# A change to a kernel

A Trainium2 kernel in raw Bass. Each change is traced through the code before it is run; then its result is given, and at the end why.

## The inputs

The reference program's inputs, by name, type and shape:

~~~text
x: float32 [8, 256, 256]
ctx_1024: float32 [8, 256, 256]
mask_BxS2_ff1: float32 [8, 256]
g_xattn: float32 [2]
g_ffn: float32 [2]
L0_ffn_Wg: float32 [256, 16]
L0_ffn_bg: float32 [16]
L0_ffn_W1: float32 [16, 256, 1024]
L0_ffn_b1: float32 [16, 1024]
L0_ffn_W2: float32 [16, 1024, 256]
L0_ffn_b2: float32 [16, 256]
L1_xattn_wq: float32 [256, 256]
L1_xattn_wk: float32 [256, 256]
L1_xattn_wv: float32 [256, 256]
L1_xattn_ln_gamma: float32 [256]
L1_xattn_ln_beta: float32 [256]
L1_xattn_dense_w: float32 [256, 256]
L1_xattn_dense_b: float32 [256]
L1_ffn_rn_g: float32 [256]
L1_ffn_rn_b: float32 [256]
L1_ffn_router_w: float32 [8, 256]
L1_ffn_router_b: float32 [8]
L1_ffn_ln_g: float32 [8, 256]
L1_ffn_ln_b: float32 [8, 256]
L1_ffn_w1: float32 [8, 256, 1024]
L1_ffn_b1: float32 [8, 1024]
L1_ffn_w2: float32 [8, 1024, 256]
L1_ffn_b2: float32 [8, 256]
~~~

## The kernel

This version passes the check below. Parts that the changes do not touch are left out, as marked.

~~~python
from contextlib import ExitStack
import numpy as np
import concourse.bass as bass
from concourse import mybir
F32, BF16, I32, U32 = mybir.dt.float32, mybir.dt.bfloat16, mybir.dt.int32, mybir.dt.uint32
ACT = mybir.ActivationFunctionType
ALU = mybir.AluOpType
AX = mybir.AxisListType
P = 128
B, S, D = 8, 256, 256
NT = B * S // P
H, DH = 16, 16
# ... lines 13 to 41 left out
def wait(e, sem, value):
    if not isinstance(value, int):
        e.wait_ge(sem, value)
        if e.engine in TICKS:
            e.sem_inc(TICKS[e.engine], 1)
    elif value > 0:
        e.wait_ge(sem, value)
# ... lines 49 to 57 left out
def attention(nc, top, a, K):
    x_sb, ctx_sb, gates, identf = K["x"], K["ctx"], K["gates"], K["identf"]
    x, ctx_in, g_x, g_f = a["x"], a["ctx_1024"], a["g_xattn"], a["g_ffn"]
    with ExitStack() as ctx:
        sb = lambda n, s, d: ctx.enter_context(nc.sbuf_tensor("a_" + n, s, d))
        ps = lambda n, s, d: ctx.enter_context(nc.psum_tensor(n, s, d))
        sem = top
# ... lines 65 to 80 left out
        ot = sb("ot", [P, S], F32)
# ... lines 82 to 100 left out
        s_s2, s_e, s_pv, s_oe, s_ot, s_n = (sem(n) for n in ("s_s2", "s_e", "s_pv", "s_oe", "s_ot", "s_n"))
        s_xw = sem("s_xw")
        block = ctx.enter_context(nc.Block())
        NX = 4
        @block.sync
        def _(e):
# ... lines 107 to 110 left out
            e.dma_start(gates[:, 0:2], g_x.rearrange("(a n) -> a n", a=1).to_broadcast([P, 2])).then_inc(s_g, 16)
            e.dma_start(gates[:, 4:6], g_f.rearrange("(a n) -> a n", a=1).to_broadcast([P, 2])).then_inc(s_g, 16)
            e.wait_ge(s_x[0], 16)
            def step(n):
# ... lines 115 to 131 left out
                if u.prepared():
                    wait(e, s_s2, (u - 4).times(4, 4))
# ... lines 134 to 147 left out
        def _(e):
# ... lines 149 to 154 left out
            e.memset(x_sb[:, NT:, :], 0.0).then_inc(s_cst, 1)
# ... lines 156 to 183 left out
            def step(n):
# ... lines 185 to 187 left out
                if m.valid():
                    r = m.mod(2)
                    src = nm[:, r].rearrange("p h c -> p c h")
                    wait(e, s_mx, m.times(HU, HU))
                    wait(e, s_mt, (m - 2).times(1, 1))
                    e.tensor_copy(mp[:, r, :, 0, :], src).then_inc(s_mp, 1)
                    wait(e, s_mp, m.times(4, 1))
                    e.tensor_tensor(mres[:], src, mp[:, r, :, 0, :], ALU.subtract).then_inc(s_mp, 1)
# ... lines 196 to 198 left out
                    e.tensor_tensor(mp[:, r, :, 2, :], mres[:], mp[:, r, :, 1, :], ALU.subtract).then_inc(s_mp, 1)
                u = n + 2
                if u.prepared():
# ... lines 202 to 206 left out
                    e.tensor_tensor(pr[:, 4, :], res[:, 0:S], pr[:, 2, :], ALU.subtract).then_inc(s_p3, 1)
                    e.tensor_tensor(pr[:, 1, :], res[:, S:2 * S], pr[:, 3, :], ALU.subtract).then_inc(s_p3, 1)
# ... lines 209 to 218 left out
        def _(e):
            e.wait_ge(s_g, 32)
            e.activation(gates[:, 2:4], gates[:, 0:2], ACT.Tanh).then_inc(s_tg, 1)
            e.activation(gates[:, 6:8], gates[:, 4:6], ACT.Tanh).then_inc(s_tg, 1)
            e.wait_ge(s_rs, 2)
            def normalise(n):
                wait(e, s_tt, (n - 2).times(1, 1))
                for c in range(2):
                    t = n.tile() + c
                    e.activation(qn[:, n.mod(2), c:c + 1, :], x_sb[:, bass.ds(t, 1), P * n.mod(2):P * n.mod(2) + P],
                                 ACT.Identity, bias=nmr[:, bass.ds(t, 1)], scale=rstd[:, bass.ds(t, 1)]).then_inc(s_qn, 1)
            def evac(m, g):
                k = m.times(2, g + 1)
                wait(e, s_pv, k)
                wait(e, s_ot, m.times(2, g))
                e.activation(ot[:], O[:, 0:S], ACT.Copy).then_inc(s_oe, 1)
            def exps(m, u):
                wait(e, s_s2, m.times(4, u + 1))
# ... lines 237 to 239 left out
            def step(n):
# ... lines 241 to 247 left out
                if u.prepared():
# ... lines 249 to 253 left out
                    e.activation(parts[:, u.mod(2), 0:6:5, :], M[:].rearrange("p (s t) -> p s t", s=2),
                                 ACT.Copy).then_inc(s_p1, 1)
                if (n - 1).valid():
# ... lines 257 to 261 left out
                    e.activation(mts[:, w.mod(2)], MT, ACT.Copy).then_inc(s_mte, 1)
# ... lines 263 to 272 left out
        def _(e):
            e.memset(k6[96:KM], 1.0).then_inc(s_ones, 1)
            for t in range(NT):
                if t % 4 == 0:
                    e.wait_ge(s_x[t // 4], 16)
                e.bn_stats(stats[:, t, :], x_sb[:, t, :]).then_inc(s_dv, 1)
            e.wait_ge(s_dv, NT)
            for t in range(NT):
                e.bn_aggr(mv[:, t, :], stats[:, t, :]).then_inc(s_dv, 1)
            e.wait_ge(s_dv, 2 * NT)
            e.wait_ge(s_tg, 2)
            e.tensor_scalar(vare[:], mv[:, :, 1], 1e-5, None, ALU.add).then_inc(s_st, 1)
            e.wait_ge(s_rs, 1)
            e.wait_ge(s_cst, 5)
            e.scalar_tensor_tensor(nmr[:, 0:NT], mv[:, :, 0], -1.0, rstd[:, 0:NT], ALU.mult, ALU.mult).then_inc(s_rs, 1)
            def norm(m, g):
                k = m.times(6, 3 * g)
                tr = O[:, 0:S].rearrange("p (c h w) -> p c h w", c=2, w=32)
                wait(e, s_ot, m.times(2, g + 1))
                e.reciprocal(rz[:], tr[:, :, :, DH]).then_inc(s_xw, 1)
                wait(e, s_xw, m.times(4, 2 * g + 1))
                e.scalar_tensor_tensor(on[:].rearrange("p c (h d) -> p (c h) d", d=DH),
# ... lines 295 to 297 left out
                                       ALU.mult, ALU.mult).then_inc(s_n, 1)
# ... lines 299 to 301 left out
                e.tensor_tensor(xs, xs, on[:], ALU.add).then_inc(s_xw, 1)
# ... lines 303 to 311 left out
            def step(n):
# ... lines 313 to 317 left out
                if u.prepared():
                    wait(e, s_p1, u.times(1, 1))
                    wait(e, s_p3, (u - 1).times(2, 2))
                    e.tensor_tensor(res[:].rearrange("p (s t) -> p s t", s=2), M[:].rearrange("p (s t) -> p s t", s=2),
                                    parts[:, u.mod(2), 0:6:5, :], ALU.subtract).then_inc(s_r1, 1)
# ... lines 323 to 330 left out
        def _(e):
# ... lines 332 to 360 left out
            def pass2(m, u):
# ... lines 362 to 373 left out
                i.then_inc(s_s2, 1)
# ... lines 375 to 384 left out
            def out_transposes(m, g):
                wait(e, s_oe, m.times(2, g + 1))
                for c in range(2):
                    i = e.transpose(O[:, P * c:P * c + P], ot[:, P * c:P * c + P], identf[:])
                i.then_inc(s_ot, 1)
# ... lines 390 to 410 left out
class Chain:
    def __init__(self, e, sem, count=0):
        self.e, self.sem, self.count = e, sem, count
    def __call__(self, ins):
        ins.then_inc(self.sem, 1)
        self.count += 1
        self.e.wait_ge(self.sem, self.count)
FF = 1024
NJ = FF // P
# ... lines 420 to 432 left out
def layer_norm_rows(sem, name, x_sb, out_sb, tmp, rounds=1, eps=1e-5):
# ... lines 434 to 436 left out
    def dve(e):
        def shift(k):
            sl = slice(GT * (k % groups), GT * (k % groups) + GT)
            e.wait_ge(s_rs, k + 1)
            e.scalar_tensor_tensor(nmr[:, sl], mv[:, sl, 0], -1.0, rstd[:, sl], ALU.mult, ALU.mult).then_inc(s_nm, 1)
        for r in range(rounds):
            src = out_sb if r else x_sb
            for g in range(groups):
# ... lines 445 to 447 left out
                for t in range(GT * g, GT * g + GT):
                    e.bn_stats(stats[:, t, :], src[:, t, :]).then_inc(s_st, 1)
                e.wait_ge(s_st, GT * (2 * k + 1))
                for t in range(GT * g, GT * g + GT):
                    e.bn_aggr(mv[:, t, :], stats[:, t, :]).then_inc(s_st, 1)
# ... lines 453 to 455 left out
                e.tensor_scalar(vare[:, GT * g:GT * g + GT], mv[:, GT * g:GT * g + GT, 1], eps, None, ALU.add).then_inc(s_var, 1)
# ... lines 457 to 462 left out
    def act(e, r, g):
        e.wait_ge(s_nm, r * groups + g + 1)
        src = out_sb if r else x_sb
# ... lines 466 to 494 left out
def expert_tiles(nc, sem, pre, K, tiles, rows_dram, y_dram, func, cols, affine, load, load_small):
    w1, w2, s_w1, s_w2, ready = K["w1"], K["w2"], K["s_w1"], K["s_w2"], K["w_ready"]
    WR = len(s_w1)
    with ExitStack() as ctx:
        sb = lambda n, s, d: ctx.enter_context(nc.sbuf_tensor(pre + n, s, d))
        ps = lambda n, s, d: ctx.enter_context(nc.psum_tensor(pre + n, s, d))
# ... lines 501 to 524 left out
        with nc.Block() as block:
            @block.sync
            def _(e):
# ... lines 528 to 552 left out
            def _(e):
# ... lines 554 to 590 left out
            def _(e):
                def step(n):
                    r = n.mod(2)
                    wait(e, s_in[n.mod(4)], n.over4(32, 32))
                    wait(e, s_d, (n - 2).times(1, 1))
                    for j in range(NJ):
                        if j % 4 == 0:
                            wait(e, s_hp, n.times(2, j // 4 + 1))
                        i = e.activation(hT[:, r, j, :], HP[r][:, j, :], func, bias=col[:, n.mod(4), j:j + 1])
                        if j % 4 == 3:
                            i.then_inc(s_h, 1)
                each(e, step, 0, tiles - 1)
            @block.vector
            def _(e):
                def evac(n):
# ... lines 606 to 608 left out
                    if affine:
                        for k in range(2):
                            i = e.tensor_scalar(rT[:, r, k, :], T[r][:, P * k:P * k + P], col[:, n.mod(4), NJ + k:NJ + k + 1],
                                                col[:, n.mod(4), NJ + 2 + k:NJ + 3 + k], ALU.mult, ALU.add)
# ... lines 613 to 615 left out
                def out(n):
# ... lines 617 to 620 left out
                    e.tensor_tensor(yo[:, r], Y[r][:, 0:D], b2b[:, n.mod(4)], ALU.add).then_inc(s_y, 1)
# ... lines 622 to 629 left out
            def _(e):
                def step(n):
                    wait(e, s_y, n.times(1, 1))
                    e.dma_start(y_dram[bass.ds(n.times(P), P), :], yo[:, n.mod(2)]).then_inc(s_st[n.mod(2)], 16)
                each(e, step, 0, tiles - 1)
                for r in range(2):
                    e.wait_ge(s_st[r], 16 * ((tiles + 1 - r) // 2))
def gather_rows(nc, sem, pre, y_dram, slots, weights, x_sb, bound, out=None):
    with ExitStack() as ctx:
# ... lines 639 to 642 left out
        with nc.Block() as block:
            @block.gpsimd
            def _(e):
                for t in range(NT):
                    for k in range(n):
                        i = t * n + k
                        if i >= 8:
                            e.wait_ge(s_c, i - 7)
                        e.indirect_dma_start(yg[:, i % 8, :], None, y_dram,
                                             bass.IndirectOffsetOnAxis(ap=slots[k][:, t:t + 1], axis=0),
                                             bounds_check=bound, oob_is_err=False).then_inc(s_g[i % 8], 16)
            @block.vector
            def _(e):
                for t in range(NT):
                    for k in range(n):
                        i = t * n + k
                        e.wait_ge(s_g[i % 8], 16 * (i // 8 + 1))
                        if k:
                            e.wait_ge(s_c, i)
                        e.scalar_tensor_tensor(x_sb[:, t, :], yg[:, i % 8, :], weights[k][:, t:t + 1], x_sb[:, t, :],
                                               ALU.mult, ALU.add).then_inc(s_c, 1)
            if out is not None:
                @block.sync
                def _(e):
                    for t in range(0, NT, 2):
                        e.wait_ge(s_c, (t + 2) * n)
                        e.dma_start(out.rearrange("b (c p) d -> p (b c) d", p=P)[:, t:t + 2, :], x_sb[:, t:t + 2, :]
                                    ).then_inc(s_o, 16)
                    e.wait_ge(s_o, 16 * (NT // 2))
def switch_layer(nc, sem, a, K):
    x_sb, gates = K["x"], K["gates"]
    with ExitStack() as ctx:
        sb = lambda n, s, d: ctx.enter_context(nc.sbuf_tensor("b_" + n, s, d))
# ... lines 676 to 680 left out
        with ExitStack() as c2:
            sb2 = lambda n, s, d: c2.enter_context(nc.sbuf_tensor("b_" + n, s, d))
            ps2 = lambda n, s, d: c2.enter_context(nc.psum_tensor("b_" + n, s, d))
# ... lines 684 to 687 left out
            xT = sb2("xT", [P, 2, 2, P], F32)
# ... lines 689 to 697 left out
            ln_dve, ln_pool, ln_act, s_ln, ln0 = layer_norm_rows(sem, "b_ln", x_sb, xn, K["ln"])
            s_t, s_te, s_l, s_cn, s_ex, s_r2, s_io = (sem("b_" + n) for n in ("t", "te", "l", "cn", "ex", "r2", "io"))
            AT_OH, AT_EX = 6, 7
            with nc.Block() as block:
                @block.sync
                def _(e):
                    e.dma_start(wg[:], a["L0_ffn_Wg"].rearrange("(k p) e -> p k e", p=P)).then_inc(s_par, 16)
                    e.dma_start(bg[:], a["L0_ffn_bg"].rearrange("(o n) -> o n", o=1)).then_inc(s_par, 16)
                    e.dma_start(b1r[:], a["L0_ffn_b1"].rearrange("e (j i) -> (e j) i", i=P)).then_inc(s_par, 16)
                @block.gpsimd
                def _(e):
                    e.iota(iw[:], pattern=[[0, NT], [-1, E0]], base=E0, channel_multiplier=0,
                           allow_small_or_imprecise_dtypes=True).then_inc(s_io, 1)
                    e.iota(tok[:], pattern=[[P, NT]], base=SKIP, channel_multiplier=1,
                           allow_small_or_imprecise_dtypes=True).then_inc(s_io, 1)
                    ln_pool(e)
                    e.wait_ge(s_rt, 1)
                    e.wait_ge(K["s_zero"], K["n_zero"])
                    for t in range(NT):
                        e.indirect_dma_start(K["buf"], bass.IndirectOffsetOnAxis(ap=slot_s[:, t:t + 1], axis=0),
                                             xn[:, t, :], None, bounds_check=E0 * CAP - 1, oob_is_err=False
                                             ).then_inc(s_sc, 16)
                    e.wait_ge(s_sc, 16 * NT)
                @block.tensor
                def _(e):
                    def logits(t):
                        e.wait_ge(s_te, t + 1)
                        for k in range(2):
                            e.matmul(Lv[:, t, :], xT[:, t % 2, k, :], wg[:, k, :], start=(k == 0), stop=False)
                        e.matmul(Lv[:, t, :], K["onesf"][0:1, :], bg[0:1, :], start=False, stop=True).then_inc(s_l, 1)
                    e.wait_ge(s_par, 48)
                    for t in range(NT):
                        e.wait_ge(s_ln, ln0 + t + 1)
# ... lines 731 to 742 left out
                def _(e):
                    for t in range(NT):
                        ln_act(e, t)
                        e.wait_ge(s_t, t + 1)
                        if t >= 2:
                            e.wait_ge(s_l, t - 1)
                        e.activation(xT[:, t % 2].rearrange("p k t -> p (k t)"), T[t % 2][:, 0:2 * P], ACT.Copy
                                     ).then_inc(s_te, 1)
                    e.wait_ge(s_b1, 1)
                    e.activation(b1T[:], T[0][:, 0:P], ACT.Copy).then_inc(s_b1, 1)
                    e.wait_ge(s_r2, AT_EX)
                    e.activation(ex[:], ex[:], ACT.Exp).then_inc(s_ex, 1)
                @block.vector
                def _(e):
# ... lines 757 to 759 left out
                    c = Chain(e, s_r2)
# ... lines 761 to 764 left out
                    c(e.tensor_tensor(ex[:], lg[:], mx.unsqueeze(2).to_broadcast([P, NT, E0]), ALU.subtract))
                    assert c.count == AT_EX
                    e.wait_ge(s_cn, 1)
                    c(e.tensor_tensor(w[:], Cv, oh[:], ALU.mult))
                    c(e.tensor_reduce(pos, w[:], axis=AX.X, op=ALU.add))
                    c(e.tensor_scalar(keep, pos, float(CAP), None, ALU.is_lt))
                    c(e.tensor_scalar(sl, pos, float(CAP - 1), float(E0 * CAP), ALU.min, ALU.add))
                    c(e.scalar_tensor_tensor(sl, wm, -float(CAP), sl, ALU.mult, ALU.add))
                    c(e.tensor_copy(slot_g[:], sl))
                    c(e.tensor_tensor(sl, sl, tok[:], ALU.subtract))
                    c(e.tensor_tensor(sl, sl, keep, ALU.mult))
                    c(e.tensor_tensor(sl, sl, tok[:], ALU.add))
                    e.tensor_copy(slot_s[:], sl).then_inc(s_rt, 1)
                    e.wait_ge(s_ex, 1)
                    c(e.tensor_reduce(se, ex[:], axis=AX.X, op=ALU.add))
                    c(e.reciprocal(g, se))
                    c(e.scalar_tensor_tensor(gk[:], g, gates[:, 6:7], keep, ALU.mult, ALU.mult))
        def load(e, n, dst1, s1, dst2, s2, w1_free, w2_free):
# ... lines 783 to 785 left out
            load_w0(e, a, n, 1, dst2, s2)
        def load_small(e, n, col, s_col, b2, s_b2):
            e.dma_start(col, b1T[:, bass.ds(n.times(NJ), NJ)]).then_inc(s_col, 16)
            e.dma_start(b2, a["L0_ffn_b2"][bass.ds(n.times(1), 1), :].to_broadcast([P, D])).then_inc(s_b2, 16)
        expert_tiles(nc, sem, "e0_", K, E0, K["buf"], K["ybuf"], ACT.Relu, NJ, False, load, load_small)
        gather_rows(nc, sem, "g0_", K["ybuf"], [slot_g], [gk], x_sb, E0 * CAP - 1)
def load_w0(e, a, n, second, dst, s):
    if second:
        src = a["L0_ffn_W2"].rearrange("e (j p) d -> p (e j) d", p=P)[:, bass.ds(n.times(NJ), NJ), :]
    else:
        src = a["L0_ffn_W1"].rearrange("e (k p) f -> p (e k) f", p=P)[:, bass.ds(n.times(2), 2), :]
    e.dma_start(dst, src).then_inc(s, 16)
def linear_attention(nc, sem, a, K):
    x_sb, ctx_sb, gates = K["x"], K["ctx"], K["gates"]
    EPS_K, EPS_LN = 1e-6, 1e-6
    W3 = 3 * D
    HW = P + HU
    with ExitStack() as ctx:
        sb = lambda n, s, d=F32: ctx.enter_context(nc.sbuf_tensor("c_" + n, s, d))
# ... lines 805 to 817 stand in the diff
        mv3 = sb("mv3", [P, 2, 3, 2])
        rs3 = sb("rs3", [P, 2, 3])
        nr3 = sb("nr3", [P, 2, 3])
        headm = sb("headm", [P, HU])
        mask = sb("mask", [P, HW])
        bd = sb("bd", [P, 2, 2, HW])
        qT = sb("qT", [P, 2, 2, P])
        zr = sb("zr", [P, 2, 2, HU])
        att = sb("att", [P, 4, D])
        mixed = sb("mixed", [P, 4, D])
        aT = sb("aT", [P, 2, 2, P])
        dn = sb("dn", [P, 2, D])
        st2 = sb("st2", [P, 2, 6])
        mv2 = sb("mv2", [P, 2, 2])
        rs2 = sb("rs2", [P, 2, 1])
        epsc = sb("epsc", [P, 1])
        flat = nc.dram_tensor("c_flat", [B, H, S, DH], F32, kind="Internal").ap()
        TX = [ps(f"TX{i}", [P, 4, P]) for i in range(2)]
        PQ = [ps(f"PQ{i}", [P, 512]) for i in range(2)]
        PK = [ps(f"PK{i}", [P, 512]) for i in range(2)]
        R = [ps(f"R{i}", [P, 512]) for i in range(2)]
# ... lines 839 to 857 stand in the diff
                c(e.memset(headm[:], 1.0))
                c(e.memset(epsc[:], EPS_LN))
                c(e.affine_select(out=headm[:], in_=headm[:], compare_op=ALU.is_ge, fill=0.0, base=0,
                                  pattern=[[-DH, HU]], channel_multiplier=1))
                c(e.affine_select(out=headm[:], in_=headm[:], compare_op=ALU.is_ge, fill=0.0, base=DH - 1,
                                  pattern=[[DH, HU]], channel_multiplier=-1))
                c(e.tensor_copy(mask[:, 0:P].rearrange("p (h d) -> p h d", d=DH), headm[:].unsqueeze(2).to_broadcast([P, HU, DH])))
                c(e.tensor_copy(mask[:, P:HW], headm[:]))
# ... lines 866 to 893 stand in the diff
                        i = e.transpose(TX[r][:, 2 + k, :], ctx_sb[:, t, P * k:P * k + P], K["identf"][:])
                    i.then_inc(s_t, 1)
                    if t:
                        proj(t - 1)
                proj(NT - 1)
# ... lines 899 to 929 stand in the diff
                    e.wait_ge(s_p, t + 1)
                    for i, src in enumerate((PQ[r][:, 0:D], PK[r][:, 0:D], PK[r][:, D:2 * D])):
                        e.bn_stats(st6[:, r, i, :], src).then_inc(s_bn, 1)
# ... lines 933 to 958 stand in the diff
            LAG = 6
            s_fl = [sem(f"c2_fl{i}") for i in range(2)]
            s_mi = [sem(f"c2_mi{i}") for i in range(4)]
            v_of = lambda t, h: qkv[:, t, 2 * D + (P + 1) * h:2 * D + (P + 1) * (h + 1)]
            @block.tensor
            def _(e):
                def sums(b):
                    wait(e, s_bd, 2 * b)
                    for h in range(2):
                        for c in range(2):
                            i = e.matmul(KVP[h][:, 0:P + 1],
                                         qkv[:, 2 * b + c, D + P * h:D + P * h + P], v_of(2 * b + c, h),
                                         start=(c == 0), stop=(c == 1))
                    i.then_inc(s_kv, 1)
                def turn_q(t):
                    wait(e, s_qe, t)
                    for h in range(2):
                        i = e.transpose(QT[:, h, :], qkv[:, t, P * h:P * h + P], K["identf"][:])
                    i.then_inc(s_qt, 1)
                def attend(t):
                    wait(e, s_qe, t + 1)
                    wait(e, s_bd, 2 * (t // 2) + 2)
                    wait(e, s_an, t)
                    for h in range(2):
                        i = e.matmul(AP_[:, h, :], qT[:, t % 2, h, :], bd[:, (t // 2) % 2, h, :], start=True, stop=True)
                    i.then_inc(s_at, 1)
                def turn_out(t):
                    wait(e, s_mi[t % 4], 16 * (t // 4 + 1))
                    wait(e, s_oe, t)
                    for h in range(2):
                        i = e.transpose(OT[:, h, :], mixed[:, t % 4, P * h:P * h + P], K["identf"][:])
                    i.then_inc(s_ot, 1)
                def dense(t):
# ... lines 992 to 999 stand in the diff
                        sums(t // 2 + 1)
                    if t < NT:
                        turn_q(t)
                    if 0 <= t - 1 < NT:
                        attend(t - 1)
                    if 0 <= t - LAG < NT:
                        turn_out(t - LAG)
                    if 0 <= t - LAG - 1 < NT:
                        dense(t - LAG - 1)
            @block.sync
            def _(e):
                for b in range(B):
                    for t in (2 * b, 2 * b + 1):
                        e.wait_ge(s_an, t + 1)
                        e.dma_start(flat[b, :, P * (t % 2):P * (t % 2) + P, :].rearrange("h n d -> n h d"),
                                    att[:, t % 4, :].rearrange("p (h d) -> p h d", d=DH)).then_inc(s_fl[b % 2], 16)
                    e.wait_ge(s_fl[b % 2], 32 * (b // 2 + 1))
                    for t in (2 * b, 2 * b + 1):
                        wait(e, s_ot, t - 3)
                        e.dma_start(mixed[:, t % 4, :], flat[b].rearrange("h (r i) d -> (h r) (i d)", i=DH)[P * (t % 2):P * (t % 2) + P, :]
                                    ).then_inc(s_mi[t % 4], 16)
            @block.scalar
            def _(e):
                for t in range(NT + LAG + 1):
                    if t < NT:
                        e.wait_ge(s_qt, t + 1)
                        wait(e, s_at, t - 1)
                        e.activation(qT[:, t % 2].rearrange("p k t -> p (k t)"), QT.rearrange("p k t -> p (k t)"), ACT.Copy).then_inc(s_qe, 1)
                    u = t - LAG
                    if 0 <= u < NT:
                        e.wait_ge(s_ot, u + 1)
                        wait(e, s_dd, u - 1)
                        e.activation(aT[:, u % 2].rearrange("p k t -> p (k t)"), OT.rearrange("p k t -> p (k t)"), ACT.Copy).then_inc(s_oe, 1)
                    u = t - LAG - 1
                    if 0 <= u < NT:
                        e.wait_ge(s_d2, 4 * u + 2)
                        e.activation(rs2[:, u % 2], mv2[:, u % 2, 1:2], ACT.Sqrt, bias=epsc[:]).then_inc(s_s2, 1)
            @block.vector
            def _(e):
                def block_diag(b):
                    e.wait_ge(s_kv, b + 1)
                    wait(e, s_at, 2 * (b - 1))
                    for h in range(2):
                        e.tensor_tensor(bd[:, b % 2, h, 0:P], KVP[h][:, 0:P], mask[:, 0:P], ALU.mult)
                        e.tensor_scalar(bd[:, b % 2, h, P:HW], mask[:, P:HW], KVP[h][:, P:P + 1], None, ALU.mult).then_inc(s_bd, 1)
                def divide(t):
                    r = t % 2
                    e.wait_ge(s_at, t + 1)
                    if t >= 4:
                        e.wait_ge(s_fl[(t // 2) % 2], 32 * (t // 4))
                    e.tensor_scalar(zr[:, r], AP_[:, :, P:HW], EPS_K, None, ALU.add).then_inc(s_z, 1)
                    e.wait_ge(s_z, 2 * t + 1)
                    e.reciprocal(zr[:, r], zr[:, r]).then_inc(s_z, 1)
                    e.wait_ge(s_z, 2 * t + 2)
                    for h in range(2):
                        i = e.tensor_tensor(att[:, t % 4, P * h:P * h + P].rearrange("p (h d) -> p h d", d=DH),
# ... lines 1056 to 1093 stand in the diff
    R_B1, R_G, R_B, R_W, R_RG, R_RB, R_END = 0, 64, 80, 96, 112, 114, 116
    with ExitStack() as ctx:
        sb = lambda n, s, d=F32: ctx.enter_context(nc.sbuf_tensor("d_" + n, s, d))
        gk = [sb(f"gk{i}", [P, NT]) for i in range(2)]
        slot = [sb(f"slot{i}", [P, NT], I32) for i in range(2)]
        par = sb("par", [P, E1, N_COL])
        etab = sb("etab", [P, 2, SLOTS], I32)
        s_par, s_rt, s_sc = sem("d_par"), sem("d_rt"), sem("d_sc")
        with ExitStack() as c2:
            sb2 = lambda n, s, d=F32: c2.enter_context(nc.sbuf_tensor("d_" + n, s, d))
            ps2 = lambda n, s, d=F32: c2.enter_context(nc.psum_tensor("d_" + n, s, d))
            z = sb2("z", [P, NT, D])
            raw = sb2("raw", [R_END, P])
            colT = sb2("colT", [P, R_END])
            rb = sb2("rb", [1, E1])
            xT = sb2("xT", [P, 2, 2, P])
# ... lines 1110 to 1122 left out
            ln_dve, ln_pool, ln_act, s_ln, ln0 = layer_norm_rows(sem, "d_ln", x_sb, z, K["ln"], rounds=2)
            s_t, s_te, s_l, s_cn, s_ex, s_r2, s_io, s_cl = (sem("d_" + n) for n in ("t", "te", "l", "cn", "ex", "r2", "io", "cl"))
            AT_BOTH, AT_DIFF = 15, 16
            with nc.Block() as block:
                @block.sync
                def _(e):
                    half = lambda n: a["L1_ffn_" + n].rearrange("e (k i) -> (e k) i", i=P)
                    e.dma_start(raw[R_B1:R_G, :], a["L1_ffn_b1"].rearrange("e (j i) -> (e j) i", i=P)).then_inc(s_par, 16)
                    e.dma_start(raw[R_G:R_B, :], half("ln_g")).then_inc(s_par, 16)
                    e.dma_start(raw[R_B:R_W, :], half("ln_b")).then_inc(s_par, 16)
                    e.dma_start(raw[R_W:R_RG, :], half("router_w")).then_inc(s_par, 16)
                    e.dma_start(raw[R_RG:R_RB, :], a["L1_ffn_rn_g"].rearrange("(k i) -> k i", i=P)).then_inc(s_par, 16)
                    e.dma_start(raw[R_RB:R_END, :], a["L1_ffn_rn_b"].rearrange("(k i) -> k i", i=P)).then_inc(s_par, 16)
                    e.dma_start(rb[:], a["L1_ffn_router_b"].rearrange("(o n) -> o n", o=1)).then_inc(s_par, 16)
                @block.gpsimd
                def _(e):
                    e.iota(iw[:], pattern=[[0, NT], [-1, E1]], base=E1, channel_multiplier=0,
                           allow_small_or_imprecise_dtypes=True).then_inc(s_io, 1)
                    e.iota(sf[:], pattern=[[1, SLOTS], [0, E1]], base=0, channel_multiplier=0,
                           allow_small_or_imprecise_dtypes=True).then_inc(s_io, 1)
                    ln_pool(e)
                    e.wait_ge(s_rt, 2)
                    e.wait_ge(K["s_zero"], K["n_zero"])
                    for t in range(NT):
                        for k in range(2):
                            e.indirect_dma_start(K["zbuf"], bass.IndirectOffsetOnAxis(ap=slot[k][:, t:t + 1], axis=0),
                                                 z[:, t, :], None, bounds_check=SLOTS * P - 1, oob_is_err=False
                                                 ).then_inc(s_sc, 16)
                    e.wait_ge(s_sc, 32 * NT)
                @block.tensor
                def _(e):
                    def logits(t):
                        e.wait_ge(s_te, t + 1)
                        for k in range(2):
                            e.matmul(Lv[:, t, :], xT[:, t % 2, k, :], colT[:, R_W + k:R_RG:2], start=(k == 0), stop=False)
                        e.matmul(Lv[:, t, :], K["onesf"][0:1, :], rb[0:1, :], start=False, stop=True).then_inc(s_l, 1)
# ... lines 1159 to 1161 left out
                    for t in range(NT):
                        e.wait_ge(s_ln, ln0 + t + 1)
# ... lines 1164 to 1175 left out
                def _(e):
                    e.wait_ge(s_cl, 1)
                    e.activation(colT[:], G[:, 0:R_END], ACT.Copy).then_inc(s_cl, 1)
                    e.wait_ge(s_cl, 2)
                    for t in range(NT):
                        ln_act(e, t)
                        e.wait_ge(s_t, t + 1)
                        if t >= 2:
                            e.wait_ge(s_l, t - 1)
                        for k in range(2):
                            i = e.activation(xT[:, t % 2, k, :], T[t % 2][:, P * k:P * k + P], ACT.Identity,
                                             scale=colT[:, R_RG + k:R_RG + k + 1], bias=colT[:, R_RB + k:R_RB + k + 1])
                        i.then_inc(s_te, 1)
                    e.wait_ge(s_r2, AT_DIFF)
                    e.activation(t1[:, 5, :], t1[:, 4, :], ACT.Exp).then_inc(s_ex, 1)
                @block.vector
                def _(e):
# ... lines 1193 to 1198 left out
                    c = Chain(e, s_r2)
# ... lines 1200 to 1204 left out
                    c(e.scalar_tensor_tensor(lg[:], oh[0][:], -3.0e38, lg[:], ALU.mult, ALU.add))
                    first_max(c, e, lg[:], E1, m2, w[:], wm, oh[1][:], iw[:])
                    c(e.tensor_tensor(both[:], oh[0][:], oh[1][:], ALU.add))
                    c(e.memset(one8, 1.0))
                    with nc.allow_low_precision("counts of at most 16"):
                        c(e.tensor_reduce(asum[:], both[:].rearrange("p t e -> p e t"), axis=AX.X, op=ALU.add))
                    assert c.count == AT_BOTH
                    c(e.tensor_tensor(dif, m2, m1, ALU.subtract))
                    assert c.count == AT_DIFF
                    e.wait_ge(s_cn, 1)
                    c(e.tensor_scalar(i8[:, 0, :], G[:, 256:256 + E1], float(P - 1), None, ALU.add))
                    c(e.tensor_scalar(i8[:, 1, :], i8[:, 0, :], 7, None, ALU.logical_shift_right))
                    c(e.tensor_copy(tf, i8[:, 1, :]))
                    c(e.tensor_tensor_scan(endt, one8, tf, 0.0, ALU.mult, ALU.add))
                    c(e.tensor_tensor(base, endt, tf, ALU.subtract))
                    c(e.tensor_scalar(base, base, float(P), None, ALU.mult))
                    c(e.tensor_tensor(cb[:], Cv, base.unsqueeze(1).to_broadcast(sh), ALU.add))
                    for k in range(2):
                        c(e.tensor_tensor(w[:], cb[:], oh[k][:], ALU.mult))
                        c(e.tensor_reduce(s1, w[:], axis=AX.X, op=ALU.add))
                        e.tensor_copy(slot[k][:], s1).then_inc(s_rt, 1)
                        e.wait_ge(s_rt, k + 1)
                    c(e.tensor_tensor(sf[:], sf[:], endt.unsqueeze(1).to_broadcast([P, SLOTS, E1]), ALU.is_ge))
                    c(e.tensor_reduce(es[:, 0, :], sf[:], axis=AX.X, op=ALU.add))
# ... lines 1229 to 1233 left out
                    c(e.tensor_scalar(pp, ed, 1.0, None, ALU.add))
                    c(e.reciprocal(pp, pp))
                    c(e.tensor_scalar(gk[0][:], pp, gates[:, 7:8], None, ALU.mult))
                    c(e.tensor_tensor(gk[1][:], gk[0][:], ed, ALU.mult))
        def entry(e, n, k, top):
            return e.value_load(etab[0:1, k, bass.ds(n.times(1), 1)], min_val=0, max_val=top)
        def load(e, n, dst1, s1, dst2, s2, w1_free, w2_free):
# ... lines 1241 to 1245 left out
            e.dma_start(dst2, a["L1_ffn_w2"].rearrange("e (j p) d -> p (e j) d", p=P)[:, bass.ds(x * NJ, NJ), :], **skip).then_inc(s2, 16)
        def load_small(e, n, col, s_col, b2, s_b2):
            x = entry(e, n, 0, E1 - 1)
            e.dma_start(col, par[:, bass.ds(x, 1), :]).then_inc(s_col, 16)
            e.dma_start(b2, a["L1_ffn_b2"][bass.ds(x, 1), :].to_broadcast([P, D])).then_inc(s_b2, 16)
        expert_tiles(nc, sem, "e1_", K, SLOTS, K["zbuf"], K["yz"], ACT.Gelu, N_COL, True, load, load_small)
        gather_rows(nc, sem, "g1_", K["yz"], slot, gk, x_sb, SLOTS * P - 1, out)
# ... lines 1253 to 1272 left out
def program(nc, a, out):
    with ExitStack() as ctx:
        sb = lambda n, s, d: ctx.enter_context(nc.sbuf_tensor(n, s, d))
        sem = lambda n: ctx.enter_context(nc.semaphore(n))
        K = {"x": sb("x_sb", [P, NT + 2, D], F32), "ctx": sb("ctx_sb", [P, NT + 2, D], F32),
             "gates": sb("gates", [P, 8], F32)}
# ... lines 1279 to 1281 left out
        K["onesf"] = sb("onesf", [1, P], F32)
# ... lines 1283 to 1295 left out
        with nc.Block() as block:
            @block.vector
            def _(e):
                e.memset(zeros[:], 0.0).then_inc(s_init, 1)
                e.memset(K["onesf"][:], 1.0).then_inc(s_init, 1)
                e.memset(K["onesb"][:], 1.0).then_inc(s_init, 1)
                e.memset(K["tri"][:], 1.0).then_inc(s_init, 1)
            @block.gpsimd
            def _(e):
                e.wait_ge(s_init, 4)
                e.affine_select(out=K["tri"][:], in_=K["tri"][:], compare_op=ALU.is_gt, fill=0.0, base=0,
                                pattern=[[1, P]], channel_multiplier=-1).then_inc(s_init, 1)
                e.wait_ge(s_init, 5)
# ... lines 1309 to 1333 left out
~~~

## The check

Each version is built for the chip and then run in the instruction-level simulator with its race detector on. The run must end, and the outputs must be finite and agree with the reference within bounds. A version can fail by a data race, a semaphore race, a deadlock, NaN or inf, wrong values, a read of memory that it has not written, or a refusal by the build. The simulator fills memory that was never written with NaN and refuses most reads of bytes that still belong to an earlier tile.

## Change 1, to the kernel above

~~~diff
--- before.py
+++ after.py
@@ -805,13 +805,12 @@
         ps = lambda n, s: ctx.enter_context(nc.psum_tensor("c_" + n, s, F32))
         wqkv = sb("wqkv", [P, 2, W3])
         wd = sb("wd", [P, 2, D])
-        gam = sb("gam", [P, W3])
-        bet = sb("bet", [P, W3])
-        db = sb("db", [P, D])
+        gam, bet = sb("gam", [P, D]), sb("bet", [P, D])
+        gamg, betg = sb("gamg", [P, D]), sb("betg", [P, D])
+        db = sb("db", [1, D])
         em = sb("em", [P, NT])
         xn = sb("xn", [P, NT, D])
         xT = sb("xT", [P, 2, 2, 2, P])
-        cT = sb("cT", [P, 2, 2, 2, P])
         qkv = sb("qkv", [P, NT, W3 + 2])
         tmp = sb("tmp", [P, 2, W3])
         st6 = sb("st6", [P, 2, 3, 6])
@@ -839,19 +838,19 @@
         s_w, s_cc = sem("c_w"), sem("c_cc")
         ln_dve, ln_pool, ln_act, s_ln, ln0 = layer_norm_rows(sem, "c_ln", x_sb, xn, K["ln"])
         (s_t, s_tx, s_p, s_sq, s_bn, s_ap, s_af, s_dv) = (sem("c_" + n) for n in ("t", "tx", "p", "sq", "bn", "ap", "af", "dv"))
-        s_fin = sem("c_fin")
+        s_fin, s_qv, s_gw, s_rl, s_mk = (sem("c_" + n) for n in ("fin", "qv", "gw", "rl", "mk"))
         with nc.Block() as block:
             @block.sync
             def _(e):
                 for i, n in enumerate(("wq", "wk", "wv")):
                     e.dma_start(wqkv[:, :, D * i:D * i + D], a["L1_xattn_" + n].rearrange("(k p) n -> p k n", p=P)).then_inc(s_w, 16)
-                    e.dma_start(gam[:, D * i:D * i + D], a["L1_xattn_ln_gamma"].rearrange("(o n) -> o n", o=1).to_broadcast([P, D])).then_inc(s_w, 16)
-                    e.dma_start(bet[:, D * i:D * i + D], a["L1_xattn_ln_beta"].rearrange("(o n) -> o n", o=1).to_broadcast([P, D])).then_inc(s_w, 16)
+                e.dma_start(gam[:], a["L1_xattn_ln_gamma"].rearrange("(o n) -> o n", o=1).to_broadcast([P, D])).then_inc(s_w, 16)
+                e.dma_start(bet[:], a["L1_xattn_ln_beta"].rearrange("(o n) -> o n", o=1).to_broadcast([P, D])).then_inc(s_w, 16)
                 e.dma_start(wd[:], a["L1_xattn_dense_w"].rearrange("(k p) n -> p k n", p=P)).then_inc(s_w, 16)
-                e.dma_start(db[:], a["L1_xattn_dense_b"].rearrange("(o n) -> o n", o=1).to_broadcast([P, D])).then_inc(s_w, 16)
+                e.dma_start(db[:], a["L1_xattn_dense_b"].rearrange("(o n) -> o n", o=1)).then_inc(s_w, 16)
                 e.dma_start(em[:], a["mask_BxS2_ff1"].rearrange("b (c p) -> p (b c)", p=P), allow_slow_non_contiguous=True).then_inc(s_w, 16)
                 clear_rows(e, K["zbuf"], K)
-                e.wait_ge(s_w, 16 * 12)
+                e.wait_ge(s_w, 16 * 8)
             @block.gpsimd
             def _(e):
                 c = Chain(e, s_cc)
@@ -866,28 +865,34 @@
                 c(e.memset(qkv[:, :, 2 * D + P:2 * D + P + 1], 1.0))
                 c(e.memset(qkv[:, :, W3 + 1:W3 + 2], 1.0))
                 ln_pool(e)
-                e.wait_ge(s_w, 16 * 12)
+                e.wait_ge(s_w, 16 * 8)
+                e.wait_ge(s_gw, 2)
                 for t in range(NT):
-                    e.wait_ge(s_ap, 3 * t + 3)
-                    c2 = Chain(e, s_af, 2 * t)
-                    c2(e.tensor_tensor(tmp[:, t % 2], tmp[:, t % 2], gam[:], ALU.mult))
-                    c2(e.tensor_tensor(tmp[:, t % 2], tmp[:, t % 2], bet[:], ALU.add))
+                    r = t % 2
+                    q = tmp[:, r, 0:D]
+                    e.wait_ge(s_ap, t + 1)
+                    c2 = Chain(e, s_af, 3 * t)
+                    c2(e.tensor_tensor(q, q, gam[:], ALU.mult))
+                    c2(e.tensor_tensor(q, q, bet[:], ALU.add))
+                    e.wait_ge(s_ln, ln0 + t + 1)
+                    c2(e.tensor_tensor(x_sb[:, t, :], x_sb[:, t, :], betg[:], ALU.add))
             @block.tensor
             def _(e):
                 def proj(t):
                     r = t % 2
-                    e.wait_ge(s_tx, 2 * t + 2)
-                    wait(e, s_ap, 3 * (t - 1))
+                    e.wait_ge(s_tx, t + 1)
+                    wait(e, s_ap, t - 1)
+                    wait(e, s_qv, 4 * (t - 2) + 2)
                     for k in range(2):
                         e.matmul(PQ[r][:, 0:D], xT[:, r, 0, k, :], wqkv[:, k, 0:D], start=(k == 0), stop=(k == 1))
                     for k in range(2):
-                        i = e.matmul(PK[r][:], cT[:, r, 0, k, :], wqkv[:, k, D:W3], start=(k == 0), stop=(k == 1))
+                        i = e.matmul(PK[r][:], xT[:, r, 1, k, :], wqkv[:, k, D:W3], start=(k == 0), stop=(k == 1))
                     i.then_inc(s_p, 1)
-                e.wait_ge(s_w, 16 * 12)
+                e.wait_ge(s_w, 16 * 8)
                 for t in range(NT):
                     r = t % 2
                     e.wait_ge(s_ln, ln0 + t + 1)
-                    wait(e, s_tx, 2 * (t - 1))
+                    wait(e, s_tx, t - 1)
                     for k in range(2):
                         e.transpose(TX[r][:, k, :], xn[:, t, P * k:P * k + P], K["identf"][:])
                     for k in range(2):
@@ -899,31 +904,42 @@
             @block.scalar
             def _(e):
                 e.wait_ge(s_cc, 8)
+                e.wait_ge(s_w, 16 * 8)
                 def move(t):
                     r = t % 2
                     e.wait_ge(s_t, t + 1)
                     wait(e, s_p, t - 1)
-                    e.activation(xT[:, r, 0].rearrange("p k t -> p (k t)"), TX[r][:, 0:2, :].rearrange("p k t -> p (k t)"), ACT.Copy).then_inc(s_tx, 1)
-                    e.activation(cT[:, r, 0].rearrange("p k t -> p (k t)"), TX[r][:, 2:4, :].rearrange("p k t -> p (k t)"), ACT.Copy).then_inc(s_tx, 1)
+                    e.activation(xT[:, r].rearrange("p s k t -> p (s k t)"), TX[r][:].rearrange("p k t -> p (k t)"), ACT.Copy).then_inc(s_tx, 1)
+                def root(t):
+                    e.wait_ge(s_bn, 6 * t + 6)
+                    e.activation(rs3[:, t % 2, :], mv3[:, t % 2, :, 1], ACT.Sqrt, bias=epsc[:]).then_inc(s_sq, 1)
                 def apply(t):
                     r = t % 2
-                    e.wait_ge(s_bn, 6 * t + 6)
-                    e.activation(rs3[:, r, :], mv3[:, r, :, 1], ACT.Sqrt, bias=epsc[:]).then_inc(s_sq, 1)
                     e.wait_ge(s_dv, 2 * t + 2)
-                    wait(e, s_fin, t - 1)
-                    for i, src in enumerate((PQ[r][:, 0:D], PK[r][:, 0:D], PK[r][:, D:2 * D])):
-                        e.activation(tmp[:, r, D * i:D * i + D], src, ACT.Identity, bias=nr3[:, r, i:i + 1],
-                                     scale=rs3[:, r, i:i + 1]).then_inc(s_ap, 1)
+                    wait(e, s_rl, t - 1)
+                    e.activation(tmp[:, r, 0:D], PQ[r][:, 0:D], ACT.Identity, bias=nr3[:, r, 0:1], scale=rs3[:, r, 0:1]).then_inc(s_ap, 1)
+                def masked(t):
+                    r = t % 2
+                    e.wait_ge(s_rl, t + 1)
+                    e.activation(qkv[:, t, D:2 * D], qkv[:, t, D:2 * D], ACT.Copy, scale=em[:, t:t + 1]).then_inc(s_mk, 1)
+                    e.activation(qkv[:, t, 2 * D:2 * D + 2 * (P + 1)].rearrange("p (h w) -> p h w", w=P + 1)[:, :, 0:P],
+                                 tmp[:, r, 2 * D:W3].rearrange("p (h w) -> p h w", w=P), ACT.Copy, scale=em[:, t:t + 1]).then_inc(s_fin, 1)
                 for t in range(NT):
                     ln_act(e, t)
                     move(t)
                     if t:
+                        root(t - 1)
+                        if t > 1:
+                            masked(t - 2)
                         apply(t - 1)
+                root(NT - 1)
+                masked(NT - 2)
                 apply(NT - 1)
+                masked(NT - 1)
             @block.vector
             def _(e):
                 ln_dve(e)
-                e.wait_ge(s_w, 16 * 12)
+                e.wait_ge(s_w, 16 * 8)
                 e.wait_ge(s_cc, 8)
                 def stats_of(t):
                     r = t % 2
@@ -933,26 +949,39 @@
                     e.wait_ge(s_bn, 6 * t + 3)
                     for i in range(3):
                         e.bn_aggr(mv3[:, r, i, :], st6[:, r, i, :]).then_inc(s_bn, 1)
+                def scaled(t):
+                    r = t % 2
                     e.wait_ge(s_sq, t + 1)
                     e.reciprocal(rs3[:, r, :], rs3[:, r, :]).then_inc(s_dv, 1)
+                    wait(e, s_rl, t - 1)
+                    wait(e, s_fin, t - 1)
+                    e.scalar_tensor_tensor(tmp[:, r, D:2 * D], PK[r][:, 0:D], mv3[:, r, 1, 0:1], gam[:], ALU.subtract, ALU.mult).then_inc(s_qv, 1)
                     e.wait_ge(s_dv, 2 * t + 1)
                     e.scalar_tensor_tensor(nr3[:, r, :], mv3[:, r, :, 0], -1.0, rs3[:, r, :], ALU.mult, ALU.mult).then_inc(s_dv, 1)
-                def finish(t):
+                    e.scalar_tensor_tensor(tmp[:, r, 2 * D:W3], PK[r][:, D:2 * D], mv3[:, r, 2, 0:1], gam[:], ALU.subtract, ALU.mult).then_inc(s_qv, 1)
+                def shifted(t):
                     r = t % 2
-                    e.wait_ge(s_af, 2 * t + 2)
-                    e.tensor_scalar(qkv[:, t, 0:2 * D], tmp[:, r, 0:2 * D], 0.0, EPS_K, ALU.max, ALU.add).then_inc(s_k, 1)
-                    e.tensor_scalar(qkv[:, t, 2 * D:2 * D + 2 * (P + 1)].rearrange("p (h w) -> p h w", w=P + 1)[:, :, 0:P],
-                                    tmp[:, r, 2 * D:W3].rearrange("p (h w) -> p h w", w=P), em[:, t:t + 1], None, ALU.mult)
-                    e.wait_ge(s_k, t + 1)
-                    e.tensor_scalar(qkv[:, t, D:2 * D], qkv[:, t, D:2 * D], em[:, t:t + 1], None, ALU.mult).then_inc(s_fin, 1)
-                s_k = sem("c_k")
+                    for i, n in ((1, 1), (2, 2)):
+                        e.wait_ge(s_qv, 4 * t + n)
+                        e.scalar_tensor_tensor(tmp[:, r, D * i:D * i + D], tmp[:, r, D * i:D * i + D], rs3[:, r, i:i + 1],
+                                               bet[:], ALU.mult, ALU.add).then_inc(s_qv, 1)
+                def rectified(t):
+                    e.wait_ge(s_af, 3 * t + 2)
+                    e.wait_ge(s_qv, 4 * t + 4)
+                    e.tensor_scalar(qkv[:, t, 0:2 * D], tmp[:, t % 2, 0:2 * D], 0.0, EPS_K, ALU.max, ALU.add).then_inc(s_rl, 1)
+                e.tensor_scalar(gamg[:], gam[:], gates[:, 3:4], None, ALU.mult).then_inc(s_gw, 1)
+                e.tensor_scalar(betg[:], bet[:], gates[:, 3:4], None, ALU.mult).then_inc(s_gw, 1)
                 for t in range(NT):
                     stats_of(t)
                     if t:
-                        finish(t - 1)
-                finish(NT - 1)
-        s_kv, s_bd, s_qt, s_qe, s_at, s_an, s_ot, s_oe, s_dd, s_db, s_d2, s_s2, s_fx = (
-            sem("c2_" + n) for n in ("kv", "bd", "qt", "qe", "at", "an", "ot", "oe", "dd", "db", "d2", "s2", "fx"))
+                        shifted(t - 1)
+                    scaled(t)
+                    if t:
+                        rectified(t - 1)
+                shifted(NT - 1)
+                rectified(NT - 1)
+        s_kv, s_bd, s_qt, s_qe, s_at, s_an, s_ot, s_oe, s_dd, s_db, s_d2, s_s2 = (
+            sem("c2_" + n) for n in ("kv", "bd", "qt", "qe", "at", "an", "ot", "oe", "dd", "db", "d2", "s2"))
         with nc.Block() as block:
             QT, AP_, OT = TX[0][:, 0:2, :], R[0][:, 0:2 * HW].rearrange("p (h w) -> p h w", h=2), TX[1][:, 0:2, :]
             KVP, DN = PQ, PK
@@ -992,8 +1021,8 @@
                     wait(e, s_oe, t + 1)
                     wait(e, s_db, t - 1)
                     for k in range(2):
-                        i = e.matmul(DN[t % 2][:, 0:D], aT[:, t % 2, k, :], wd[:, k, :], start=(k == 0), stop=(k == 1))
-                    i.then_inc(s_dd, 1)
+                        e.matmul(DN[t % 2][:, 0:D], aT[:, t % 2, k, :], wd[:, k, :], start=(k == 0), stop=False)
+                    e.matmul(DN[t % 2][:, 0:D], K["onesf"][0:1, :], db[0:1, :], start=False, stop=True).then_inc(s_dd, 1)
                 sums(0)
                 for t in range(NT + LAG + 1):
                     if t % 2 == 0 and t // 2 + 1 < B:
@@ -1056,38 +1085,31 @@
                                             AP_[:, h, 0:P].rearrange("p (h d) -> p h d", d=DH),
                                             zr[:, r, h, :].unsqueeze(2).to_broadcast([P, HU, DH]), ALU.mult)
                     i.then_inc(s_an, 1)
-                def after_dense(t):
+                def dense_stats(t):
+                    e.wait_ge(s_dd, t + 1)
+                    e.bn_stats(st2[:, t % 2, :], DN[t % 2][:, 0:D]).then_inc(s_d2, 1)
+                    e.wait_ge(s_d2, 4 * t + 1)
+                    e.bn_aggr(mv2[:, t % 2, :], st2[:, t % 2, :]).then_inc(s_d2, 1)
+                def dense_norm(t):
                     r = t % 2
-                    e.wait_ge(s_dd, t + 1)
-                    wait(e, s_fx, 4 * (t - 1))
-                    e.tensor_tensor(dn[:, r], DN[r][:, 0:D], db[:], ALU.add).then_inc(s_db, 1)
-                    e.wait_ge(s_db, t + 1)
-                    e.bn_stats(st2[:, r, :], dn[:, r]).then_inc(s_d2, 1)
-                    e.wait_ge(s_d2, 4 * t + 1)
-                    e.bn_aggr(mv2[:, r, :], st2[:, r, :]).then_inc(s_d2, 1)
+                    e.wait_ge(s_d2, 4 * t + 2)
+                    e.scalar_tensor_tensor(dn[:, r], DN[r][:, 0:D], mv2[:, r, 0:1], gamg[:], ALU.subtract, ALU.mult).then_inc(s_db, 1)
                     e.wait_ge(s_s2, t + 1)
                     e.reciprocal(rs2[:, r], rs2[:, r]).then_inc(s_d2, 1)
                     e.wait_ge(s_d2, 4 * t + 3)
-                    e.tensor_scalar(dn[:, r], dn[:, r], mv2[:, r, 0:1], rs2[:, r], ALU.subtract, ALU.mult).then_inc(s_d2, 1)
+                    e.wait_ge(s_db, t + 1)
+                    e.scalar_tensor_tensor(x_sb[:, t, :], dn[:, r], rs2[:, r], x_sb[:, t, :], ALU.mult, ALU.add).then_inc(s_d2, 1)
                 s_z = sem("c2_z")
                 block_diag(0)
                 for t in range(NT + LAG + 1):
                     if t % 2 == 0 and t // 2 + 1 < B:
                         block_diag(t // 2 + 1)
+                    if 0 <= t - LAG - 1 < NT:
+                        dense_stats(t - LAG - 1)
                     if 0 <= t - 1 < NT:
                         divide(t - 1)
                     if 0 <= t - LAG - 1 < NT:
-                        after_dense(t - LAG - 1)
-            @block.gpsimd
-            def _(e):
-                for t in range(NT):
-                    r = t % 2
-                    e.wait_ge(s_d2, 4 * t + 4)
-                    c = Chain(e, s_fx, 4 * t)
-                    c(e.tensor_tensor(dn[:, r], dn[:, r], gam[:, 0:D], ALU.mult))
-                    c(e.tensor_tensor(dn[:, r], dn[:, r], bet[:, 0:D], ALU.add))
-                    c(e.tensor_scalar(dn[:, r], dn[:, r], gates[:, 3:4], None, ALU.mult))
-                    c(e.tensor_tensor(x_sb[:, t, :], x_sb[:, t, :], dn[:, r], ALU.add))
+                        dense_norm(t - LAG - 1)
 def top2_layer(nc, sem, a, K, out):
     x_sb, gates = K["x"], K["gates"]
     N_COL = NJ + 4
~~~

### Trace

1. Hunks in order.
 - Allocation: gam/bet shrink to [P, D]; gamg, betg are new; db becomes [1, D]; cT goes.
 - Semaphores: s_qv, s_gw, s_rl, s_mk are new.
 - Sync: s_w falls from 12 DMAs to 8.
 - Pool: gamma and beta on the q third only, plus x_sb += betg; s_af counts 3 per tile.
 - Tensor: s_tx counts 1 per tile; proj waits on s_ap and s_qv.
 - Scalar: one move; root, apply and masked are separate.
 - Vector: scaled, shifted, rectified.
 - Second block: dense bias by matmul, dense_stats/dense_norm, Pool part gone, s_fx gone.

2. DMA count: wq, wk, wv are 3; gam, bet, wd, db, em are 5; total 8. Every wait reads 16 * 8. The old count was 3*3+3 = 12, so the form agrees. clear_rows is left out and uses K. All waits want the full total, so no partial count is met.

3. Space: removed per partition: gam and bet 2*3072, db 1024, cT 2*2*2*128*4 = 4096, in all 11264 bytes. Added: four of 1024 and db at 1024 = 5120. Usage falls.

4. xT has shape [P, 2, 2, 2, P], so xT[:, r] is (s, k, t) with 512 elements. TX[r] is [P, 4, P], 512 fp32, one bank. TX slots 0:2 come from xn and 2:4 from ctx. proj uses xT[:, r, 0] for q and xT[:, r, 1] for K and V, which matches. Axis names "p s k t" fit four dims after r is indexed.

5. TX reuse: transposes of t wait s_tx >= t-1, meaning tile t-2 was moved; s_tx increments in order on ScalarE. move(t) waits s_p >= t-1, so proj(t-2) has read xT[r]. Both hold.

6. PQ/PK reuse: proj(t) writes PQ[r], PK[r] after t-2. Readers of t-2: bn_stats (Vector), apply (PQ, s_ap), scaled's two STTs (PK, s_qv). Wait s_ap >= t-1 covers apply(t-2). Wait s_qv >= 4(t-2)+2 for PK. Is count 4(t-2)+2 unambiguous? Vector order: stats(t), shifted(t-1), scaled(t), rectified(t-1). s_qv order: scaled 0 (1,2), shifted 0 (3,4), scaled 1 (5,6). All are on one FIFO engine. For t=2: value 2; for t=3: 6. For t=1, 4(-1)+2 = -2, skipped by wait. bn_stats of t-2 is covered because scaled follows root, which waited s_bn 6t+6. Closed.

7. Scalar order for iteration t: ln_act(t), move(t), root(t-1), masked(t-2), apply(t-1). Trip t=1: root(0) waits s_bn 6, given by stats_of(0), which waits s_p 1; proj(0) is issued after transposes of tile 1, which need ln_act(0), already issued. apply(0) waits s_dv 2, from scaled(0). Vector's scaled(0) waits s_sq 1 from root(0), s_rl and s_fin skipped. Then Vector iteration 1: stats_of(1) waits s_p 2, proj(1) after transposes of tile 2, needing ln_act(0), already issued: no block. proj(1) waits s_ap 0, so skipped.

8. Vector trip 1 goes on: shifted(0) waits s_qv 1, 2; scaled(1) waits s_sq 2, from root(1) at Scalar trip t=2, after move(2). move(2) waits s_t 3 and s_p 1. root(1) waits s_bn 12. Then masked(0) waits s_rl 1, from rectified(0), which stands after scaled(1). scaled(1) has waits s_rl >= 0 and s_fin >= 0, both skipped. rectified(0) waits s_af 2 (Pool, from apply(0)) and s_qv 4. It runs, masked(0) runs, apply(1) runs.

9. Middle, Vector trip t=2: scaled(2) needs root(2) (Scalar trip 3), s_rl >= 1 and s_fin >= 1. masked(0) was in Scalar trip 2. Scalar trip 3 reaches root(2) after apply(1), which needs s_dv 4 from scaled(1) and s_rl >= 0. stats_of(2) needs proj(2), which waits s_ap 1 and s_qv 2, and follows the transposes of tile 3, needing ln_act(0). All precede. Last: root(15), masked(14), apply(15), masked(15); Vector trip 15: scaled(15) needs root(15), s_rl 14, s_fin 14 (masked(13), trip 15); rectified(14); then masked(14) and apply(15), needing s_rl 14. No cycle.

10. Pool: trip t waits s_ap t+1, then af chain, then s_ln ln0+t+1 before x_sb[:, t] changes. Is x_sb[t]'s LN reading done? xn[t] being ready means its source was read in normalisation by ln_act; bn_stats preceded it. Whether s_ln is raised by ScalarE or by the unseen ln_pool, it marks xn[t], as the transposes rely on it. Pool runs its loop after ln_pool(e), which existed before. betg: s_gw 2 is awaited by Pool.

11. Does x_sb += betg match? The old result is x + gate*(norm*gam + bet); now x + betg, then dn = (DN-mean)*gam*gate, times rs, plus x. Equal.

12. ScalarE/Vector buffers. tmp q third: apply(t) writes after s_rl >= t-1, so rectified(t-2) has read it; Pool finished before that. tmp K/V: scaled(t) waits s_rl t-1 and s_fin t-1: masked(t-2) read V. rs3[r]: root(t) overwrites slot r while tile t-2's readers are shifted(t-2), nr3 and apply(t-2). Are they ordered? root(t) waits s_bn 6t+6, whose last increments come from stats_of(t) on Vector. Vector's shifted(t-2) ran in trip t-1, and rectified(t-2) after it waits s_qv 4(t-2)+4, so shifted finished before stats_of(t). apply(t-2) is earlier on ScalarE itself, and stats_of(t) follows rectified(t-2), which waited s_af and hence s_ap. mv3[r] is rewritten by stats_of(t)'s bn_aggr, after scaled(t-2) finished by the same s_qv wait; nr3's read is covered by apply waiting s_dv.

13. scaled: the reciprocal in place, then nr3 waits s_dv 2t+1. apply waits 2t+2. shifted reads rs3 one tile after reciprocal with the s_dv wait passed. shifted(t) waits s_qv 4t+1, 4t+2; between, scaled(t) already gave both. Does increment 4t+3 confuse 4t+2? Vector completion follows FIFO, and both earlier ones were given in trip t.

14. scaled reads mv3 written by bn_aggr: s_sq is met only after root waited s_bn 6t+6. gam and bet come under s_w. V's raw value: tmp V = (V-mean)*gam*rs+bet, then masked by em; K is rectified then masked, as before. masked's K is in place on ScalarE after s_rl. Copy with a pointer scale: `ACT.Copy, scale=em[:, t:t + 1]`. The Trainium skill's ScalarE page lets scale be a [128,1] pointer; ids 128 and so on get Copy handling, and it lists no ban on this. bias is left at its default.

15. rectified writes qkv 0:2D on Vector; masked writes K and V blocks with ones untouched. qkv memsets of ones were awaited by s_cc 8. s_mk is never waited on, which is harmless, and the Block end orders the next block.

16. Second block: dense matmul with onesf[0:1, :] as lhsT [1, P] and db[0:1, :] [1, D]: adds the bias to all rows. onesf was memset in program's first block. DN[r] reuse: dense(t) waits s_db t-1, so dense_norm(t-2) read DN. dense_stats(t-2) precedes, since s_db's STT waited s_d2 4t+2.

17. s_d2 per tile: bn_stats 1, aggr 2, reciprocal 3, final 4. Scalar's Sqrt waits 4u+2. Can 4t+1 be met by others? All increments are Vector FIFO: tile t-1's fourth comes before tile t's stats. Wait 4t+1 needs every earlier one. rs2[r] overwritten by Sqrt(u) after s_d2 4u+2, beyond tile u-2's count 4u-4. mv2[r] rewritten by aggr(t) after 4t+1, beyond its readers. dn[r] reuse: STT of t follows 4t+2, so the final op of t-2 finished.

18. Deadlock in block two: dense_stats(t) is now before divide. Vector trip T: block_diag, dense_stats(T-7), divide(T-1), dense_norm. dense(T-7) on PE in trip T comes after sums, turn_q(T), attend(T-1), turn_out(T-6). turn_out(T-6) waits s_mi of tile T-6. At T=7: tile 1 needs flat of batch 0, tiles 0, 1 divided at T=1, 2. At T=8: turn_out(2) needs batch 1: tiles 2, 3, divided at trip 4. For T=8 that is four trips earlier, so PE is not held by Vector. attend(7) waits s_an 7, from divide(6) in trip 7. Scalar's Sqrt(T-7) follows aT(T-6), whose s_ot comes just before dense(T-7). block_diag(T/2+1) waits s_at T, from attend(T-1), which stands before dense in PE's trip T. No cycle. The last trip, T=22, has only dense_stats(15) and dense_norm(15).

19. Legality: each Vector scalar_tensor_tensor has one PSUM tensor (PK or DN) and an SBUF gam or gamg, within the one-PSUM-input rule of the Trainium skill's PSUM page. Pool touches only SBUF. Bank sharing: Vector reads PK[r] while ScalarE reads PQ, in other banks; apply(t) runs after s_bn and s_dv, so bn_stats has left PQ[r].

20. Dropping the old Pool block removes the s_fx waits; dn's readers are now Vector alone and are ordered by s_d2. x_sb[t] is written by Pool in block one and by Vector in block two, with a Block end between. The semaphore total grows by two (four added, s_k and s_fx gone); the total itself cannot be formed from the printed lines.

21. Weighing: no fault was found. The riskiest new access is root(t) overwriting rs3[r] while shifted(t-2) might still read it; `e.wait_ge(s_qv, 4 * t + 4)` in rectified, ahead of stats_of(t), closes it. The Copy activation with a per-partition scale is the remaining doubt at build. The forecast is a pass.

Verdict before the run: it passes the check (chance of passing: 83 in 100).

### Result

The version passed the check.

## Why change 1 passed

A near version failed with a data race:

~~~text
RaceCondition: Single-core race (core 0)
READ(c_mv2) without proper synchronization with prior op WRITE(c_mv2) which is DVE instruction #786, but this READ is only synchronized with DVE instructions through #785.
Prior Instruction I-6092 : DVE BNStatsAggregate wait:S[c2_d2]>=41 out=[dt.float32@c_mv2_set:[[4, 128], [1, 2]]] in=[dt.float32@c_st2_set:[[12, 128], [1, 6]]]  update:S[c2_d2]++1
[cut]
~~~

From that version to this one:

~~~diff
--- before.py
+++ after.py
@@ -1093,4 +1093,5 @@
                 def dense_norm(t):
                     r = t % 2
+                    e.wait_ge(s_d2, 4 * t + 2)
                     e.scalar_tensor_tensor(dn[:, r], DN[r][:, 0:D], mv2[:, r, 0:1], gamg[:], ALU.subtract, ALU.mult).then_inc(s_db, 1)
                     e.wait_ge(s_s2, t + 1)
~~~

The place most easily broken is the read of `mv2[:, r, 0:1]` in `dense_norm(t)`, just after `bn_aggr` in `dense_stats(t)` wrote it on the same engine. The added `e.wait_ge(s_d2, 4 * t + 2)` counts that `bn_aggr` as finished.

The rule is on the Trainium skill's VectorE page: the drain after each Vector op does not make a same-engine read-after-write safe, and a [P,1] statistic used as the next op's scalar, with no semaphore between, was read stale.

The near version lacks only that wait. Its message names the aggregate that waited for 41 = 4 * 10 + 1, so tile 10, as the unsynchronised write. The cut message does not print the reader; likely it is the first `scalar_tensor_tensor` of `dense_norm(10)`.

Tile 10 falls in trip 17. Tiles 0 to 9 fall in trips 7 to 16, where `divide(t - 1)` runs between the two calls, and its wait on `s_z` for `2 * t + 2` comes after a later Vector instruction. From trip 17 `divide` no longer runs and nothing stands between.

In the kernel before the change, `e.wait_ge(s_s2, t + 1)` preceded the only Vector reader of `mv2`; the Sqrt raising `s_s2`, its other reader, waits for `4 * u + 2`. The new first read stands ahead of that wait.

On a chip. No chip run of this version is shown, and a pass in the simulator leaves that open.

The trace in hindsight. The forecast was right. Step 16 came nearest: it states that the STT raising `s_db` waited for `s_d2` at 4t+2. Step 17 recounts the four `s_d2` increments, but tests `mv2` only for overwriting and never says that the wait protects the read after `bn_aggr`. Step 21 instead ranks `rs3` as riskiest; its closing line does hold.

Step 19 is false: "each Vector scalar_tensor_tensor has one PSUM tensor (PK or DN)". Of the six written in the changed Vector code, three read PSUM (PK twice, DN once); those for `nr3`, `shifted` and `x_sb` read none. The one-PSUM-input rule still holds.

Step 14 is loose in "ids 128 and so on get Copy handling": of the ids 4, 128 and 129, only 128 gets it, and the page on activation tables says so.

Step 10 rested on left-out lines about `s_ln`. The result settles the build doubt over `ACT.Copy` with a pointer scale, and the unformed space and semaphore totals.

To carry over. When a change moves the first read of a Vector statistic ahead of a cross-engine wait that used to cover it, look for a wait on the statistic's own increment. Test the last trips too, where work that stood in between has run out.
